# A change to a kernel

A Trainium2 kernel in Tile. Each change is traced through the code before it is run; then its result is given, and at the end why.

## The inputs

From the reference program:

~~~python
kernel_name = 'mk_prb_d4_jaxref_r8_2ae51d'
~~~

The reference program's inputs, by name, type and shape:

~~~text
L0_attn_x: float32 [16, 256, 128]
L0_attn_log_A: float32 [128, 64]
L0_attn_B_param: float32 [128, 64]
L0_attn_C_param: float32 [128, 64]
L0_attn_D_param: float32 [128]
L0_attn_log_dt: float32 [128]
L0_attn_ln_gamma: float32 [128]
L0_attn_ln_beta: float32 [128]
L0_attn_W_out: float32 [128, 128]
L0_attn_b_out: float32 [128]
L0_ffn_ln_scale: float32 [128]
L0_ffn_ln_bias: float32 [128]
L0_ffn_gate_w: float32 [8, 128]
L0_ffn_Wg: float32 [8, 128, 256]
L0_ffn_Wu: float32 [8, 128, 256]
L0_ffn_Wd: float32 [8, 256, 128]
L0_ffn_sWg: float32 [128, 256]
L0_ffn_sWu: float32 [128, 256]
L0_ffn_sWd: float32 [256, 128]
L1_attn_Wq: float32 [128, 128]
L1_attn_Wk: float32 [128, 128]
L1_attn_Wv: float32 [128, 128]
L1_attn_Wo: float32 [128, 128]
L1_attn_bo: float32 [128]
L1_ffn_w_gate: int32 [384, 128]
L1_ffn_w_up: int32 [384, 128]
L1_ffn_w_down: int32 [128, 384]
L2_attn_Wq: float32 [128, 128]
L2_attn_bq: float32 [128]
L2_attn_Wk: float32 [128, 128]
L2_attn_bk: float32 [128]
L2_attn_Wv: float32 [128, 128]
L2_attn_bv: float32 [128]
L2_attn_Wo: float32 [128, 128]
L2_attn_bo: float32 [128]
L2_ffn_w1_w: float32 [512, 128]
L2_ffn_w1_s: float32 [512]
L2_ffn_w2_w: float32 [512, 128]
L2_ffn_w2_s: float32 [512]
L2_ffn_h1_w: float32 [512, 512]
L2_ffn_h1_s: float32 [512]
L2_ffn_h2_w: float32 [512, 512]
L2_ffn_h2_s: float32 [512]
L2_ffn_w3_w: float32 [128, 512]
L2_ffn_w3_s: float32 [128]
L3_attn_Wq: float32 [128, 128]
L3_attn_Wk: float32 [128, 128]
L3_attn_Wv: float32 [128, 128]
L3_attn_Wo: float32 [128, 128]
L3_ffn_cn_w1: float32 [128, 128]
L3_ffn_cn_b1: float32 [128]
L3_ffn_cn_w2: float32 [128, 64]
L3_ffn_cn_b2: float32 [64]
L3_ffn_cn_w3: float32 [64, 32]
L3_ffn_cn_b3: float32 [32]
L3_ffn_cn_w4: float32 [32, 1]
L3_ffn_cn_b4: float32 [1]
L3_ffn_gc_w1: float32 [128, 64]
L3_ffn_gc_b1: float32 [64]
L3_ffn_gc_w2: float32 [64, 32]
L3_ffn_gc_b2: float32 [32]
L3_ffn_gc_w3: float32 [32, 1]
L3_ffn_gc_b3: float32 [1]
L3_ffn_adaptive_range: float32 [1]
~~~

## The kernel

This version passes the check below. Parts that the changes do not touch are left out, as marked.

~~~python
from contextlib import ExitStack, contextmanager
import numpy as np
import concourse.bass as bass
import concourse.tile as tile
from concourse import mybir
from concourse._compat import with_exitstack
F32 = mybir.dt.float32
BF16 = mybir.dt.bfloat16
I32 = mybir.dt.int32
AF = mybir.ActivationFunctionType
ALU = mybir.AluOpType
AX = mybir.AxisListType
PSUM = bass.MemoryType.PSUM
DRAM = bass.MemoryType.DRAM
P = 128
B, S, D = 16, 256, 128
NBLK = 8
NT = 4
E = 8
EPS = 1e-5
ISQ = float(1.0 / np.sqrt(8.0))
NEG = -1e30
HALVES = (range(0, 4), range(4, 8))
SLOTS = 256
# ... lines 25 to 31 stand in the diff
           w1=512, w2=512, h1=2048, h2=2048, w3=512)
PK3 = dict(wq=256, wk=256, wv=128, wo=128, c1=128, c2=64, c3=32, c4=128, g1=64, g2=32, g3=128,
           cb1=1, cb2=1, cb3=1, cb4=1, gb1=1, gb2=1, gb3=1, ar=1)
def columns(spec):
    at, out = 0, {}
    for name, n in spec.items():
        out[name] = slice(at, at + n)
        at += n
    return out, at
@with_exitstack
def program(ctx: ExitStack, tc: tile.TileContext, x, consts, consts0, rows, pk0, w0s, w0e, pk1, pk1i, pk2, pk3, out):
    nc = tc.nc
    cp = ctx.enter_context(tc.tile_pool(name="keep", bufs=1))
    dp = ctx.enter_context(tc.tile_pool(name="dram", bufs=1, space=DRAM))
    psum = {}
    def bank(name):
        return psum["now"].tile([P, 512], F32, tag="ps", name=name)
# ... lines 49 to 51 left out
    def banks(singles, pairs):
        with ExitStack() as st:
            tag = f"{len(psum)}_{singles}"
            psum["now"] = st.enter_context(
                tc.tile_pool(name=f"ps{tag}", bufs=singles, space=PSUM, reuse_waits="tile")
            )
            if pairs:
                psum["pairs"] = st.enter_context(
                    tc.tile_pool(name=f"pp{tag}", bufs=pairs, space=PSUM, reuse_waits="tile")
                )
            psum[tag] = True
            yield
    order = mybir.DependencyInfo(mybir.DependencyClass.NoSync, mybir.DependencyReason.DATA)
    def load(pool, src, spec, name, dt=F32, eng=None, behind=None):
        cols, n = columns(spec)
        t = pool.tile([P, n], dt, tag=name, name=name)
        d = (eng or nc.gpsimd).dma_start(out=t, in_=src)
        if behind:
            tc.add_manual_dep(d.ins, behind.ins.name, order, reason="not ahead of it")
        return {k: t[:, s] for k, s in cols.items()}
    X = [cp.tile([P, NT, D], F32, tag=f"x{i}", name=f"x{i}") for i in range(NBLK)]
# ... lines 73 to 78 stand in the diff
    row = cp.tile([1, 2, D], F32, tag="row", name="row")
    ones = cp.tile([1, P], F32, tag="ones", name="ones")
    nc.vector.memset(ones, 1.0)
    ident = C["ident"]
    xT = [cp.tile([P, 512], F32, tag=f"xT{i}", name=f"xT{i}") for i in range(NBLK)]
    def mm(o, l, r, start=True, stop=True):
        nc.tensor.matmul(o, l, r, start=start, stop=stop)
    def inv_std(pool, mv, n, name):
        v = pool.tile([P, n], F32, tag="rvar", name=f"v_{name}")
        nc.vector.tensor_scalar(v, mv[:, :, 1], EPS, None, ALU.add)
        return inv_sqrt(pool, v, n, name)
    def inv_sqrt(pool, v, n, name):
        r = pool.tile([P, n], F32, tag="rstd", name=name)
        a = pool.tile([P, n], F32, tag="rnew", name=f"n_{name}")
        nc.vector.tensor_scalar(a.bitcast(I32), v.bitcast(I32), 1, None, ALU.logical_shift_right)
        nc.vector.tensor_scalar(r.bitcast(I32), a.bitcast(I32), -1.0, float(0x5F3759DF), ALU.mult, ALU.add)
        for _ in range(3):
            nc.vector.tensor_tensor(a, r, r, ALU.mult)
            nc.vector.scalar_tensor_tensor(a, a, -0.5, v, ALU.mult, ALU.mult)
            nc.vector.scalar_tensor_tensor(r, a, 1.5, r, ALU.add, ALU.mult)
        return r
    def stats(pool, src, mv, name):
        st = pool.tile([P, NT, 6], F32, tag="bst", name=name)
        for t in range(NT):
            nc.vector.bn_stats(st[:, t, :], src[:, t, :])
            nc.vector.bn_aggr(mv[:, t, :], st[:, t, :])
    def normalise(dst, src, mv, r, at):
        for t in range(NT):
            nc.vector.tensor_scalar(
                dst[:, t, :], src[:, t, :], mv[:, at + t, 0:1], r[:, at + t : at + t + 1],
                ALU.subtract, ALU.mult,
            )
    def transpose4(src, name):
        ps = bank(name)
        for t in range(NT):
            nc.tensor.transpose(ps[:, t * P : (t + 1) * P], src[:, t, :], ident)
        return ps
# ... lines 116 to 121 left out
    for n in range(2):
# ... lines 123 to 126 left out
        vals.append(t)
    pick, after, before = (cp.tile([P, n], BF16, tag=k, name=k) for k, n in (("pick", 128), ("after", 64), ("before", 64)))
    for k, t in (("pick", pick), ("after", after), ("before", before)):
        nc.vector.tensor_copy(t, C[k])
    def norm_steps(pool, blocks, layer, into=None):
        n = len(blocks) * NT
        mv = pool.tile([P, n, 2], F32, tag="mvs", name=f"mv{layer}_{blocks[0]}")
        for k, i in enumerate(blocks):
            stats(pool, X[i], mv[:, k * NT : (k + 1) * NT, :], f"st{layer}_{i}")
            yield
        r = inv_std(pool, mv, n, f"r{layer}_{blocks[0]}")
        for k, i in enumerate(blocks):
            t = into(i) if into else pool.tile([P, NT, D], F32, tag="xn", name=f"xn{layer}_{i}")
            normalise(t, X[i], mv, r, k * NT)
            yield
# ... lines 142 to 150 stand in the diff
        W1 = load(cp, pk1, PK1, "pk1", eng=nc.scalar)
        ones2 = wp.tile([P, P], F32, tag="ones2", name="ones2")
        nc.vector.memset(ones2, 1.0)
        sync = mybir.DependencyInfo(mybir.DependencyClass.Sync, mybir.DependencyReason.DATA)
# ... lines 155 to 230 stand in the diff
            V.tensor_reduce(sm, pr, AX.X, ALU.add)
            V.reciprocal(sm, sm)
            V.tensor_tensor(pr, pr, wide(sm), ALU.mult)
            for src, m, oh in ((pr, m1, oh1), (p2, m2, oh2)):
                V.tensor_reduce(m, src, AX.X, ALU.max)
                V.tensor_tensor(oh, src, wide(m), ALU.is_equal)
                V.tensor_tensor(oh, oh, rank, ALU.mult)
                V.tensor_reduce(cm, oh, AX.X, ALU.max)
                V.tensor_tensor(oh, oh, wide(cm), ALU.is_equal)
# ... lines 240 to 309 stand in the diff
            tc.add_to_no_dep_group(f"scatter{hf}", d.ins)
            for z in zeroed[hf]:
                tc.add_manual_dep(d.ins, z.ins.name, sync, reason="zeros before slots")
# ... lines 313 to 356 stand in the diff
                        tensor=kd.tensor, offset=kd.offset + (64 * h + c) * 384,
# ... lines 358 to 363 stand in the diff
            toes[g] = sp.tile([P, 4, 256], F32, tag="blk", name=f"toe{g}", bufs=8)
            src = bass.AP(tensor=kd.tensor, offset=kd.offset + g * 4 * 384, ap=[[1, P], [384, 4], [1, 256]])
            return nc.sync.dma_start(out=toes[g], in_=src)
        def conv(q):
            ps = bank(f"cv{q}")
            for n in range(4):
                toe = toes.pop(4 * q + n)
                for at, k in ((1, 128), (0, 0)):
                    for c in range(4):
                        u = Z[:, at : at + 2, :, 16 * q + 4 * n + c].rearrange("p h b -> p (h b)")
                        mm(
                            ps[32 * c : 32 * c + 32, n * P : (n + 1) * P], u, toe[:, c, k : k + P],
                            n == 0 and at == 1, n == 3 and at == 0,
                        )
            y = sp.tile([P, 4, P], F32, tag="yc", name=f"yc{q}")
            back = bass.AP(tensor=ps.tensor, offset=ps.offset + P - 1, ap=[list(ps.ap[0]), [P, 4], [-1, P]])
            nc.scalar.copy(y, back)
            dst = bass.AP(
                tensor=ycd.tensor, offset=ycd.offset + 16 * q * B * S, ap=[[P, P], [4 * B * S, 4], [1, P]]
            )
            nc.sync.dma_start(out=dst, in_=y)
        def again(i):
            return wp.tile([P, NT, D], F32, tag=f"xn{i}", name=f"xn1_{i}")
        def shared_expert(i):
            h = sp.tile([P, 2, 512], F32, tag="h", name=f"h{i}", bufs=2)
            for c in range(2):
                pg, pu = bank(f"pg{i}_{c}"), bank(f"pu{i}_{c}")
                mm(pg, shared[:, c, :], xT[i])
                mm(pu, shared[:, 2 + c, :], xT[i])
                nc.scalar.activation(h[:, c, :], pg, AF.Silu)
                nc.vector.tensor_tensor(h[:, c, :], h[:, c, :], pu, ALU.mult)
            py = bank(f"py{i}")
            for t in range(NT):
                for c in range(2):
                    mm(py[:, t * P : (t + 1) * P], h[:, c, t * P : (t + 1) * P], shared[:, 4 + c, :], c == 0, c == 1)
# ... lines 399 to 413 stand in the diff
            assert len(scatters[hf]) == 2 * HN
            xs = live.setdefault(k, {})["xs"] = sp.tile([P, SLOTS // P, D], F32, tag="xs", name=f"xs{k}", bufs=8)
            d = nc.sync.dma_start(
                out=xs, in_=XS[hf][j * SLOTS : (j + 1) * SLOTS, :].rearrange("(t p) d -> p t d", p=P)
            )
            for s in scatters[hf]:
                tc.add_manual_dep(d.ins, s.ins.name, sync, reason="slots filled")
            return d
        def turn_slots(k):
            v = live[k]
            ps = bank(f"xsT{k}")
            for t in range(SLOTS // P):
                nc.tensor.transpose(ps[:, t * P : (t + 1) * P], v["xs"][:, t, :], ident)
            v["xT"] = sp.tile([P, SLOTS], F32, tag="xsT", name=f"xsT{k}", bufs=3)
            nc.scalar.copy(v["xT"], ps[:, 0:SLOTS])
        def up_slots(k):
# ... lines 430 to 435 left out
            h = v["h"] = sp.tile([P, 2 * SLOTS], F32, tag="hs", name=f"hs{k}", bufs=3)
            nc.scalar.activation(h, pg, AF.Silu)
            nc.vector.tensor_tensor(h, h, pu, ALU.mult)
        def down_slots(k):
            v, (hf, j) = live.pop(k), jobs[k]
            py = bank(f"sy{k}")
            for t in range(SLOTS // P):
                for c in range(2):
                    o = c * SLOTS + t * P
                    mm(py[:, t * P : (t + 1) * P], v["h"][:, o : o + P], v["w"][:, 4 + c, :], c == 0, c == 1)
            ys = sp.tile([P, SLOTS // P, D], F32, tag="ys", name=f"ys{k}", bufs=3)
            nc.vector.tensor_copy(ys, py[:, 0:SLOTS].rearrange("p (t d) -> p t d", d=D))
            return nc.sync.dma_start(out=YS[hf][j * SLOTS : (j + 1) * SLOTS, :].rearrange("(t p) d -> p t d", p=P), in_=ys)
        fetched = {}
        def fetch_outputs(hf, n):
            for k in range(2):
# ... lines 452 to 458 stand in the diff
            x = X[i][:, n % NT, :]
            for k in range(2):
                m = top[k][:, hf * HN + n : hf * HN + n + 1]
                nc.vector.scalar_tensor_tensor(x, fetched.pop((hf, n, k)), m, x, ALU.mult, ALU.add)
# ... lines 463 to 502 stand in the diff
                    out=yT[:, :, 4 * n : 4 * n + 4, :],
# ... lines 504 to 524 stand in the diff
                if k + AHEAD < NJ:
                    fetch_slots(k + AHEAD)
                if k + 2 < NJ:
                    turn_slots(k + 2)
                if k + 1 < NJ:
                    up_slots(k + 1)
                if k % 2 == 0 and 1 <= k // 2 <= NBLK:
                    mixed(k // 2 - 1)
                stored = down_slots(k)
                n -= 4
                if 0 <= n < 12:
                    combine(0, n)
                    if n == 7:
                        norms.append(norm_steps(sp, (0, 1), 1, again))
# ... lines 539 to 563 left out
    fp = ctx.enter_context(tc.tile_pool(name="work", bufs=2))
    def norm_half(blocks, layer):
        mv = fp.tile([P, 4 * NT, 2], F32, tag="mv", name=f"mv{layer}_{blocks[0]}")
# ... lines 567 to 570 left out
            t = fp.tile([P, NT, D], F32, tag="xn", name=f"xn{layer}_{i}")
# ... lines 572 to 574 left out
    def attention(ap_, kp_, blocks, w, layer, beside=iter(())):
# ... lines 576 to 630 left out
        def maxima(i, bl, step):
            t, name, o = blk[i], f"{layer}_{i}_{bl}", bl * S
            parts, cut = (
# ... lines 634 to 639 left out
            M = t["M", bl]
            sc = [pair(f"sc{step}{n}_{name}") for n in range(2)]
            wide = 128 if step == 2 else 256
# ... lines 643 to 646 left out
            for n in range(2):
                for c, at in parts:
                    nk = 64 * (c + 1)
                    dst = M[:, c, :, 2 * n : 2 * n + 2].rearrange("p t g -> p g t")
                    src = sc[n][:, :, 0 : 2 * wide].rearrange("p g (t k) -> p g t k", t=2)[:, :, :, at : at + nk]
# ... lines 652 to 674 left out
        def weights(i, bl, step):
            t, name = blk[i], f"{layer}_{i}_{bl}"
            parts, cut = (
# ... lines 678 to 683 left out
            E = t["E", bl, step] = ap_.tile([P, 4, 2 * wide], F32, tag=f"E{step}", name=f"E{step}_{name}", bufs=1)
# ... lines 685 to 725 left out
        with tc.manual_schedule(engines={mybir.EngineType.PE, mybir.EngineType.Activation, mybir.EngineType.DVE}):
# ... lines 727 to 760 left out
    with tc.tile_pool(name="l1w", bufs=1) as wp:
# ... lines 762 to 766 left out
        with banks(2, 3), tc.tile_pool(name="l1a", bufs=2) as sp:
            cTs = attention(sp, wp, range(NBLK), W1, 1, rest())
        with banks(8, 0), tc.tile_pool(name="l1", bufs=2, reuse_waits="tile") as sp:
# ... lines 770 to 788 left out
    with banks(8, 0), tc.tile_pool(name="l2w", bufs=1) as wp, tc.tile_pool(name="l2", bufs=2) as sp:
# ... lines 790 to 811 left out
            m = sp.tile([P, 2, S], F32, tag="m2", name=f"m2_{i}")
# ... lines 813 to 832 left out
        for blocks in HALVES:
            norm_half(blocks, 2)
            for i in blocks:
# ... lines 836 to 857 left out
                po = bank(f"po2_{i}")
# ... lines 859 to 866 left out
    with tc.tile_pool(name="l3w", bufs=1) as wp:
# ... lines 868 to 875 left out
        with banks(2, 3), tc.tile_pool(name="l3a", bufs=2) as sp:
# ... lines 877 to 879 left out
        with banks(8, 0), tc.tile_pool(name="l3", bufs=2, reuse_waits="tile") as sp:
            for blocks in HALVES:
# ... lines 882 to 898 left out
                base = sp.tile([P, 8], F32, tag="base", name=f"base_{b0}")
# ... lines 900 to 922 left out
                for n, i in enumerate(blocks):
                    po = bank(f"po3_{i}")
# ... lines 925 to 931 left out
def pack(spec, parts, dtype=np.float32):
# ... lines 933 to 938 left out
def constants():
    i = np.arange(P)
    twist = np.zeros((P, P), np.float32)
    for to, of, sign in ((0, 64, 1), (32, 96, -1), (64, 0, -1), (96, 32, 1)):
# ... lines 943 to 945 left out
    return pack(CONST, dict(
        ident=np.eye(P),
# ... lines 948 to 952 left out
        after=np.where(np.arange(64)[None, :] > (i % 64)[:, None], NEG, 0.0),
        before=np.where(np.arange(64)[None, :] < (i % 64)[:, None], NEG, 0.0),
    )), pack(CONST0, dict(
        fine=np.broadcast_to(15 - np.arange(16), (P, 16)),
        coarse=np.broadcast_to(240 - 16 * np.arange(16), (P, 16)),
        rank=np.broadcast_to(8 - np.arange(8), (P, 8)),
        upper=i[:, None] < i[None, :],
        fills=np.broadcast_to(SLOTS * np.arange(8), (P, 8)),
        lower=np.broadcast_to((np.arange(E)[None, :] < np.arange(E)[:, None]).reshape(1, -1), (P, E * E)),
        tileno=np.broadcast_to(np.arange(TILES), (P, TILES)),
        rowno=i[:, None],
    ))
def per_partition(v, rows=P):
    return np.asarray(v).reshape(-1, rows).T
def across(v, n=P):
    v = np.asarray(v).reshape(1, -1)
    return np.broadcast_to(v, (n, v.shape[1]))
# ... lines 970 to 984 left out
def layout(v):
    a0 = {k[8:]: a for k, a in v.items() if k.startswith("L0_attn_")}
# ... lines 987 to 993 left out
    ex = np.zeros((P, E + 1, 6, 128), np.float32)
    for e in range(E + 1):
        g, u, d = (f0["sWg"], f0["sWu"], f0["sWd"]) if e == 0 else (f0["Wg"][e - 1], f0["Wu"][e - 1], f0["Wd"][e - 1])
        ex[:, e, 0:2] = np.asarray(g).reshape(P, 2, 128)
        ex[:, e, 2:4] = np.asarray(u).reshape(P, 2, 128)
        ex[:, e, 4:6] = np.asarray(d).reshape(2, P, 128).transpose(1, 0, 2)
    rows = np.stack([np.asarray(b) for b in (a1["bo"], a2["bo"])])[None]
    col = lambda b: np.asarray(b).reshape(-1, 1)
    consts, consts0 = constants()
    return {
        "x": np.asarray(a0["x"]).reshape(B * S, D),
        "consts": consts,
        "consts0": consts0,
        "rows": rows,
# ... lines 1008 to 1014 stand in the diff
        "w0e": ex[:, 1:].transpose(1, 0, 2, 3).reshape(E * P, -1),
        "pk1": pack(PK1, dict(wq=headed(a1["Wq"]), wk=headed(a1["Wk"]), wv=paired(a1["Wv"]), wo=a1["Wo"])),
        "pk1i": pack(PK1I, dict(
            gate=np.asarray(f1["w_gate"]).T, up=np.asarray(f1["w_up"]).T, down=chunked(np.asarray(f1["w_down"]).T),
        ), np.int32),
        "pk2": pack(PK2, dict(
            wq=np.asarray(a2["Wq"]).T, wk=np.asarray(a2["Wk"]).T, wv=np.asarray(a2["Wv"]).T, wo=np.asarray(a2["Wo"]).T,
            bq=col(a2["bq"]), bk=col(a2["bk"]), bv=col(a2["bv"]),
            s1=per_partition(f2["w1_s"]), s2=per_partition(f2["w2_s"]), t1=per_partition(f2["h1_s"]),
            t2=per_partition(f2["h2_s"]), s3=across(f2["w3_s"]),
            w1=np.asarray(f2["w1_w"]).T, w2=np.asarray(f2["w2_w"]).T,
            h1=chunked(np.asarray(f2["h1_w"]).T), h2=chunked(np.asarray(f2["h2_w"]).T), w3=chunked(np.asarray(f2["w3_w"]).T),
        )),
        "pk3": pack(PK3, dict(
            wq=headed(np.asarray(a3["Wq"]).T), wk=headed(np.asarray(a3["Wk"]).T), wv=paired(np.asarray(a3["Wv"]).T),
# ... lines 1030 to 1036 left out
def kernel(**inputs):
# ... lines 1038 to 1041 left out
    for name, a in layout(inputs).items():
        a = np.ascontiguousarray(a)
        arrays[f"in_{name}"] = a
        args.append(nc.dram_tensor(f"in_{name}", a.shape, mybir.dt.from_np(a.dtype), kind="ExternalInput").ap())
    args.append(nc.dram_tensor("out_0", (B * S, D), F32, kind="ExternalOutput").ap())
# ... lines 1047 to 1050 left out
~~~

## The check

Each version is built for the chip and then run in the instruction-level simulator with its race detector on. The run must end, and the outputs must be finite and agree with the reference within bounds. A version can fail by a data race, a semaphore race, a deadlock, NaN or inf, wrong values, a read of memory that it has not written, or a refusal by the build. The simulator fills memory that was never written with NaN and refuses most reads of bytes that still belong to an earlier tile. Tile gives a tile its slot at its first write; tiles of one tag take their slots in the order in which the code first writes them, while other ready work may be reordered; a deadlock over slots is found when the kernel is built. The race detector takes semaphore waits and drains, with what follows from them, as order. Queue order serves between TensorE's matmuls and transposes, except in the row-tile case below; on another engine it does not order a compute instruction's write after an earlier compute instruction's read, whatever the distance. It also counts as data races, when nothing orders them, two engines on one PSUM bank and 32-partition quadrant, reads included; two matmuls from different row tiles of one tiling mode into one bank and quadrant; and two Pool instructions in which different Q7 cores both read or both write the same 16 partitions, the cores being counted from each operand's start partition. A wait on an engine's compute instruction covers its earlier compute instructions. Most reads of SBUF or PSUM bytes last written under another tensor's name are refused, padding included.

## Change 1, to the kernel above

~~~diff
--- before.py
+++ after.py
@@ -25,7 +25,7 @@
 TILES = B * S // SLOTS + E - 1
 CONST = dict(ident=128, bones=128, twist=128, hmask=2, hone=2, pick=128, after=64, before=64)
 CONST0 = dict(fine=16, coarse=16, rank=8, upper=128, fills=8, lower=64, tileno=TILES, rowno=1)
-PK0 = dict(log_a=64, bpar=64, cpar=64, log_dt=64, dpar=32, lns=1, lnb=1, gate=8, gamma=128, beta=128, wout=128, bout=128)
+PK0 = dict(log_a=64, bpar=64, cpar=64, log_dt=64, dpar=32, lns=1, lnb=1, gate=8, gamma=1, beta=1, wout=128, bout=128)
 PK1 = dict(wq=256, wk=256, wv=128, wo=128)
 PK1I = dict(gate=384, up=384, down=384)
 PK2 = dict(wq=128, wk=128, wv=128, wo=128, bq=1, bk=1, bv=1, s1=4, s2=4, t1=4, t2=4, s3=128,
@@ -73,6 +73,10 @@
     xv = x.rearrange("(i n p) d -> i p n d", p=P, n=NT)
     ov = out.rearrange("(i n p) d -> i p n d", p=P, n=NT)
     xin = [nc.sync.dma_start(out=X[0], in_=xv[0])]
+    early = ctx.enter_context(ExitStack())
+    wp = early.enter_context(tc.tile_pool(name="l0w", bufs=1))
+    W0 = load(wp, pk0, PK0, "pk0", eng=nc.scalar)
+    W0.update(load(wp, consts0, CONST0, "consts0", eng=nc.scalar))
     C = load(cp, consts, CONST, "consts", eng=nc.scalar)
     for i in range(1, NBLK):
         xin.append(nc.sync.dma_start(out=X[i], in_=xv[i]))
@@ -142,9 +146,7 @@
             ps = transpose4(t, f"xnT{layer}_{i}")
             nc.scalar.copy(xT[i], ps)
             yield
-    with banks(8, 0), tc.tile_pool(name="l0w", bufs=1) as wp, tc.tile_pool(name="l0", bufs=2) as sp:
-        W0 = load(wp, pk0, PK0, "pk0", eng=nc.scalar)
-        W0.update(load(wp, consts0, CONST0, "consts0", eng=nc.scalar))
+    with early, banks(8, 0), tc.tile_pool(name="l0", bufs=2) as sp:
         shared = wp.tile([P, 6, 128], F32, tag="shared", name="shared")
         nc.scalar.dma_start(out=shared.rearrange("p a b -> p (a b)"), in_=w0s)
         nc.scalar.dma_start(out=row, in_=rows)
@@ -155,76 +157,94 @@
         Z = wp.tile([P, 3, B, D], F32, tag="Z", name="Z")
         zero = Z[:, 0]
         nc.vector.memset(zero, 0.0)
-        XS, YS, zeroed = [], [], []
+        XS, YS, fills, zeroed = [], [], [], [[], []]
         for hf in range(2):
             XS.append(dp.tile([TILES * SLOTS, D], F32, tag=f"XS{hf}", name=f"XS{hf}"))
             YS.append(dp.tile([TILES * SLOTS, D], F32, tag=f"YS{hf}", name=f"YS{hf}"))
             flat = XS[hf].rearrange("(p n) d -> p n d", p=P)
             n = TILES * SLOTS // P
-            zeroed.append([
-                nc.sync.dma_start(out=flat[:, k : min(k + B, n), :], in_=zero[:, 0 : min(B, n - k), :]) for k in range(0, n, B)
-            ])
-            for z in zeroed[hf]:
-                tc.add_manual_dep(z.ins, xin[-1].ins.name, sync, reason="inputs first")
+            fills.append([(flat[:, k : min(k + B, n), :], zero[:, 0 : min(B, n - k), :]) for k in range(0, n, B)])
         HN = NBLK // 2 * NT
         N = NBLK * NT
         scatters = [[], []]
-        def prepare():
-            xn = [wp.tile([P, NT, D], F32, tag=f"xn{i}", name=f"xn{i}") for i in range(NBLK)]
-            logits = sp.tile([P, N, E], F32, tag="logits", name="logits", bufs=1)
-            small = lambda name, hf, *shape: sp.tile([P, *shape], F32, tag=name, name=f"{name}_{hf}")
-            made = []
-            for hf, blocks in enumerate(HALVES):
-                mv = small("mv0", hf, HN, 2)
-                for n, i in enumerate(blocks):
-                    stats(sp, X[i], mv[:, n * NT : (n + 1) * NT, :], f"st0_{i}")
-                r = inv_std(sp, mv, HN, f"r0_{hf}")
-                r1, off = (small(k, hf, HN) for k in ("r1", "off"))
-                nc.vector.tensor_tensor(r1, r, r, ALU.mult)
-                nc.vector.tensor_tensor(r1, r1, mv[:, :, 1], ALU.mult)
-                nc.vector.tensor_scalar(r1, r1, EPS, None, ALU.add)
-                r1 = inv_sqrt(sp, r1, HN, f"r1_{hf}n")
-                nc.vector.tensor_tensor(r1, r1, r, ALU.mult)
-                nc.vector.scalar_tensor_tensor(off, mv[:, :, 0], -1.0, r1, ALU.mult, ALU.mult)
-                made.append((mv, r))
-                for n, i in enumerate(blocks):
-                    ps = bank(f"zT{i}")
-                    for t in range(NT):
-                        k = n * NT + t
-                        z = Z[:, 1 + t % 2, 2 * i + t // 2, :]
-                        nc.scalar.activation(z, X[i][:, t, :], AF.Identity, bias=off[:, k : k + 1], scale=r1[:, k : k + 1])
-                        nc.tensor.transpose(ps[:, t * P : (t + 1) * P], z, ident)
-                    rT = sp.tile([P, 512], F32, tag="rT", name=f"rT{i}")
-                    nc.scalar.activation(rT, ps, AF.Identity, bias=W0["lnb"], scale=W0["lns"])
-                    lg = bank(f"lg{i}")
-                    for t in range(NT):
-                        mm(lg[:, t * E : (t + 1) * E], rT[:, t * P : (t + 1) * P], W0["gate"])
-                    nc.vector.tensor_copy(
-                        logits[:, i * NT : (i + 1) * NT, :], lg[:, 0 : NT * E].rearrange("p (t e) -> p t e", e=E)
-                    )
-            for i in range(NBLK):
-                affine(i)
-            return xn, made, logits
-        def normalised(xn, made):
-            for i in range(NBLK):
-                mv, r = made[i // 4]
-                normalise(xn[i], X[i], mv, r, i % 4 * NT)
-                ps = transpose4(xn[i], f"xnT{i}")
-                nc.scalar.copy(xT[i], ps)
-        def affine(i):
-            z = Z[:, 1:3, 2 * i : 2 * i + 2, :]
-            for k, op in (("gamma", ALU.mult), ("beta", ALU.add)):
-                nc.vector.tensor_tensor(z, z, W0[k].unsqueeze(1).unsqueeze(1).to_broadcast([P, 2, 2, D]), op)
-        def route(logits):
-            red = lambda name, bufs=1: sp.tile([P, N], F32, tag=name, name=name, bufs=bufs)
-            full = lambda name, bufs=1: sp.tile([P, N, E], F32, tag=name, name=name, bufs=bufs)
-            wide = lambda a: a.unsqueeze(2).to_broadcast([P, N, E])
-            half = lambda a: a.rearrange("p (f n) e -> p f n e", f=2)
-            rank = W0["rank"].unsqueeze(1).to_broadcast([P, N, E])
+        xn = [wp.tile([P, NT, D], F32, tag=f"xn{i}", name=f"xn{i}") for i in range(NBLK)]
+        small = lambda name, hf, *shape: sp.tile([P, *shape], F32, tag=name, name=f"{name}_{hf}")
+        V = nc.vector
+        mvs, lgs = {}, {}
+        def clear(hf):
+            for o, i in fills[hf]:
+                zeroed[hf].append(nc.sync.dma_start(out=o, in_=i))
+        def spread(hf, ns):
+            if hf not in mvs:
+                mvs[hf] = small("mv0", hf, HN, 2)
+            for n in ns:
+                stats(sp, X[HALVES[hf][n]], mvs[hf][:, n * NT : (n + 1) * NT, :], f"st0_{hf}{n}")
+        def scales(hf):
+            mv = mvs[hf]
+            v = small("rv0", hf, 2, HN)
+            V.tensor_scalar(v[:, 0], mv[:, :, 1], EPS, None, ALU.add)
+            V.scalar_tensor_tensor(v[:, 1], v[:, 0], EPS, mv[:, :, 1], ALU.mult, ALU.add)
+            r = inv_sqrt(sp, v.rearrange("p a n -> p (a n)"), 2 * HN, f"r0_{hf}")
+            r, r1 = r[:, 0:HN], r[:, HN : 2 * HN]
+            off, offz, rho = (small(k, hf, HN) for k in ("off", "offz", "rho"))
+            V.scalar_tensor_tensor(off, mv[:, :, 0], -1.0, r, ALU.mult, ALU.mult)
+            V.scalar_tensor_tensor(offz, mv[:, :, 0], -1.0, r1, ALU.mult, ALU.mult)
+            V.tensor_tensor(rho, v[:, 0], r, ALU.mult)
+            V.tensor_tensor(rho, rho, r1, ALU.mult)
+            mvs[hf] = (mv, r, r1, off, offz, rho)
+        def rows_by_act(dst, src, r, off, k):
+            nc.scalar.activation(dst, src, AF.Identity, bias=off[:, k : k + 1], scale=r[:, k : k + 1])
+        def plain(hf, n, by_act):
+            i = HALVES[hf][n]
+            mv, r, _, off, _, _ = mvs[hf]
+            if by_act:
+                for t in range(NT):
+                    rows_by_act(xn[i][:, t, :], X[i][:, t, :], r, off, n * NT + t)
+            else:
+                normalise(xn[i], X[i], mv, r, n * NT)
+        def turned(hf, n):
+            i = HALVES[hf][n]
+            ps = transpose4(xn[i], f"xnT{i}")
+            nc.scalar.copy(xT[i], ps)
+        def bare(hf, n):
+            i = HALVES[hf][n]
+            _, _, r1, _, off, _ = mvs[hf]
+            for t in range(NT):
+                rows_by_act(Z[:, 1 + t % 2, 2 * i + t // 2, :], X[i][:, t, :], r1, off, n * NT + t)
+        def router(hf, n):
+            i = HALVES[hf][n]
+            if hf not in lgs:
+                lgs[hf] = small("logits", hf, HN, E)
+            lg = bank(f"lg{i}")
+            for t in range(NT):
+                mm(lg[:, t * E : (t + 1) * E], xT[i][:, t * P : (t + 1) * P], gates[:, 0])
+            ks = slice(n * NT, (n + 1) * NT)
+            V.tensor_tensor(
+                lgs[hf][:, ks, :], lg[:, 0 : NT * E].rearrange("p (t e) -> p t e", e=E),
+                mvs[hf][5][:, ks].unsqueeze(2).to_broadcast([P, NT, E]), ALU.mult,
+            )
+        gates = wp.tile([P, 2, E], F32, tag="gates", name="gates")
+        level = wp.tile([P, E], F32, tag="level", name="level")
+        def gate_parts():
+            for k, n in enumerate(("lns", "lnb")):
+                V.tensor_scalar(gates[:, k], W0["gate"], W0[n], None, ALU.mult)
+            ps = bank("level")
+            mm(ps[:, 0:E], ones2, gates[:, 1])
+            V.tensor_copy(level, ps[:, 0:E])
+        slots = cp.tile([P, 2, 2, HN], I32, tag="slots", name="slots")
+        top = [cp.tile([P, N], F32, tag=f"m{k}", name=f"m{k}") for k in range(2)]
+        rows_of = wp.tile([P, 2, TILES], I32, tag="rows", name="rows")
+        def route(hf):
+            red = lambda name: sp.tile([P, HN], F32, tag=name, name=f"{name}{hf}", bufs=1)
+            full = lambda name: sp.tile([P, HN, E], F32, tag=name, name=f"{name}{hf}", bufs=1)
+            per_e = lambda name, *shape: sp.tile([P, *shape], F32, tag=name, name=f"{name}{hf}", bufs=1)
+            wide = lambda a: a.unsqueeze(2).to_broadcast([P, HN, E])
+            rank = W0["rank"].unsqueeze(1).to_broadcast([P, HN, E])
+            logits = lgs[hf]
+            m1, m2 = (m[:, hf * HN : (hf + 1) * HN] for m in top)
             mx, sm, cm = red("mx"), red("sm"), red("cm")
-            m1, m2 = (cp.tile([P, N], F32, tag=k, name=k) for k in ("m1", "m2"))
             pr, p2, oh1, oh2, both = full("pr"), full("p2"), full("oh1"), full("oh2"), full("both")
-            V = nc.vector
+            V.tensor_tensor(logits, logits, level.unsqueeze(1).to_broadcast([P, HN, E]), ALU.add)
             V.tensor_reduce(mx, logits, AX.X, ALU.max)
             V.tensor_tensor(pr, logits, wide(mx), ALU.subtract)
             nc.scalar.activation(pr, pr, AF.Exp)
@@ -240,70 +260,63 @@
                 if src is pr:
                     V.scalar_tensor_tensor(p2, oh, -2.0, pr, ALU.mult, ALU.add)
             V.tensor_tensor(both, oh1, oh2, ALU.add)
-            small = lambda name, *shape: sp.tile([P, 2, *shape], F32, tag=name, name=name, bufs=1)
-            per = small("per", E)
-            V.tensor_reduce(per, half(both).rearrange("p f n e -> p f e n"), AX.X, ALU.add)
-            tot = bank("tot")
-            mm(tot[:, 0 : 2 * E], ones2, per.rearrange("p f e -> p (f e)"))
-            pos = bank("pos")
+            per = per_e("per", E)
+            V.tensor_reduce(per, both.rearrange("p n e -> p e n"), AX.X, ALU.add)
+            tot = bank(f"tot{hf}")
+            mm(tot[:, 0:E], ones2, per)
+            pos = bank(f"pos{hf}")
             flat = both.rearrange("p n e -> p (n e)")
-            mm(pos[:, 0 : N * E], W0["upper"], flat)
-            mm(pos[:, N * E : 2 * N * E], ones2, flat)
-            run = [half(full(f"run{k}")) for k in range(2)]
-            V.memset(run[0][:, :, 0:1, :], 0.0)
+            mm(pos[:, 0 : HN * E], W0["upper"], flat)
+            mm(pos[:, HN * E : 2 * HN * E], ones2, flat)
+            run = [full(f"run{k}") for k in range(2)]
+            V.memset(run[0][:, 0:1, :], 0.0)
             V.tensor_copy(
-                run[0][:, :, 1:HN, :],
-                pos[:, N * E : 2 * N * E].rearrange("p (f n e) -> p f n e", f=2, e=E)[:, :, 0 : HN - 1, :],
+                run[0][:, 1:HN, :],
+                pos[:, HN * E : 2 * HN * E].rearrange("p (n e) -> p n e", e=E)[:, 0 : HN - 1, :],
             )
             k = 1
             while k < HN:
-                V.tensor_copy(run[1][:, :, 0:k, :], run[0][:, :, 0:k, :])
-                V.tensor_tensor(run[1][:, :, k:HN, :], run[0][:, :, k:HN, :], run[0][:, :, 0 : HN - k, :], ALU.add)
+                V.tensor_copy(run[1][:, 0:k, :], run[0][:, 0:k, :])
+                V.tensor_tensor(run[1][:, k:HN, :], run[0][:, k:HN, :], run[0][:, 0 : HN - k, :], ALU.add)
                 run.reverse()
                 k *= 2
-            cmp, tl, st, en = small("cmp", E, 8), small("tl", E), small("st", E), small("en", E)
-            V.tensor_copy(per, tot[:, 0 : 2 * E].rearrange("p (f e) -> p f e", f=2))
+            cmp, tl, st, en = per_e("cmp", E, 8), per_e("tl", E), per_e("st", E), per_e("en", E)
+            V.tensor_copy(per, tot[:, 0:E])
             V.tensor_tensor(
-                cmp, per.unsqueeze(3).to_broadcast([P, 2, E, 8]),
-                W0["fills"].unsqueeze(1).unsqueeze(1).to_broadcast([P, 2, E, 8]), ALU.is_gt,
+                cmp, per.unsqueeze(2).to_broadcast([P, E, 8]), W0["fills"].unsqueeze(1).to_broadcast([P, E, 8]), ALU.is_gt
             )
             V.tensor_reduce(tl, cmp, AX.X, ALU.add)
             V.tensor_tensor(
-                cmp, tl.unsqueeze(2).to_broadcast([P, 2, E, E]),
-                W0["lower"].rearrange("p (a b) -> p a b", a=E).unsqueeze(1).to_broadcast([P, 2, E, E]), ALU.mult,
+                cmp, tl.unsqueeze(1).to_broadcast([P, E, E]), W0["lower"].rearrange("p (a b) -> p a b", a=E), ALU.mult
             )
             V.tensor_reduce(st, cmp, AX.X, ALU.add)
             V.tensor_tensor(en, st, tl, ALU.add)
             base = full("base")
             V.tensor_scalar(st, st, float(SLOTS), None, ALU.mult)
-            V.tensor_tensor(half(base), run[0], st.unsqueeze(2).to_broadcast([P, 2, HN, E]), ALU.add)
-            V.tensor_tensor(base, base, pos[:, 0 : N * E].rearrange("p (n e) -> p n e", e=E), ALU.add)
-            si = cp.tile([P, 2, N], I32, tag="slots", name="slots")
+            V.tensor_tensor(base, run[0], st.unsqueeze(1).to_broadcast([P, HN, E]), ALU.add)
+            V.tensor_tensor(base, base, pos[:, 0 : HN * E].rearrange("p (n e) -> p n e", e=E), ALU.add)
             for k, oh in enumerate((oh1, oh2)):
                 V.tensor_tensor(oh, oh, base, ALU.mult)
                 V.tensor_reduce(cm, oh, AX.X, ALU.add)
-                last = V.tensor_copy(si[:, k, :], cm)
-            which, te = small("which", TILES, E), small("te", TILES)
+                V.tensor_copy(slots[:, hf, k, :], cm)
+            which, te = per_e("which", TILES, E), per_e("te", TILES)
             V.tensor_tensor(
-                which, en.unsqueeze(2).to_broadcast([P, 2, TILES, E]),
-                W0["tileno"].unsqueeze(1).unsqueeze(3).to_broadcast([P, 2, TILES, E]), ALU.is_le,
+                which, en.unsqueeze(1).to_broadcast([P, TILES, E]),
+                W0["tileno"].unsqueeze(2).to_broadcast([P, TILES, E]), ALU.is_le,
             )
             V.tensor_reduce(te, which, AX.X, ALU.add)
             V.tensor_scalar(te, te, float(E - 1), float(P), ALU.min, ALU.mult)
-            V.tensor_scalar(te, te, W0["rowno"], None, ALU.add)
-            ri = wp.tile([P, 2, TILES], I32, tag="rows", name="rows")
-            V.tensor_copy(ri, te)
+            V.tensor_copy(rows_of[:, hf, :], te)
             V.tensor_tensor(sm, m1, m2, ALU.add)
             V.tensor_scalar(sm, sm, EPS, None, ALU.add)
             V.reciprocal(sm, sm)
             V.tensor_tensor(m1, m1, sm, ALU.mult)
             V.tensor_tensor(m2, m2, sm, ALU.mult)
-            return (m1, m2), si, ri, last
         def at_rows(idx):
             return bass.IndirectOffsetOnAxis(ap=idx, axis=0)
         def scatter(hf, n, k):
             d = nc.gpsimd.indirect_dma_start(
-                out=XS[hf][:, :], out_offset=at_rows(slots[:, k, hf * HN + n : hf * HN + n + 1]),
+                out=XS[hf][:, :], out_offset=at_rows(slots[:, hf, k, n : n + 1]),
                 in_=xn[HALVES[hf][n // NT]][:, n % NT, :], in_offset=None,
             )
             tc.declare_no_dep(d.ins, group=f"scatter{hf}", reason="different slots")
@@ -313,44 +326,47 @@
             scatters[hf].append(d)
         kd = dp.tile([P, 384], F32, tag="kd", name="kd")
         kt = wp.tile([P, 2, 16, 16], F32, tag="kt", name="kt")
-        def lag_weights():
+        nc.gpsimd.memset(kt, 0.0)
+        parts = {}
+        def lag_rates():
             rate, cb, dt = (wp.tile([P, 64], F32, tag=k, name=k) for k in ("rate", "cb", "dt"))
             nc.scalar.activation(dt, W0["log_dt"], AF.Exp)
-            nc.vector.tensor_scalar(rate, W0["log_a"], 80.0, None, ALU.min)
+            V.tensor_scalar(rate, W0["log_a"], 80.0, None, ALU.min)
             nc.scalar.activation(rate, rate, AF.Exp)
-            nc.vector.scalar_tensor_tensor(rate, rate, -1.0, dt, ALU.mult, ALU.mult)
-            nc.vector.tensor_scalar(rate, rate, NEG, None, ALU.max)
-            nc.vector.tensor_tensor(cb, W0["bpar"], dt, ALU.mult)
-            nc.vector.tensor_tensor(cb, cb, W0["cpar"], ALU.mult)
-            parts = {}
+            V.scalar_tensor_tensor(rate, rate, -1.0, dt, ALU.mult, ALU.mult)
+            V.tensor_scalar(rate, rate, NEG, None, ALU.max)
+            V.tensor_tensor(cb, W0["bpar"], dt, ALU.mult)
+            V.tensor_tensor(cb, cb, W0["cpar"], ALU.mult)
+            parts.update(rate=rate, cb=cb)
+        def lag_powers():
             for k in ("fine", "coarse"):
                 t = parts[k] = sp.tile([P, 64, 16], F32, tag="h", name=f"lag_{k}", bufs=2)
-                nc.vector.tensor_tensor(
-                    t, rate.unsqueeze(2).to_broadcast([P, 64, 16]), W0[k].unsqueeze(1).to_broadcast([P, 64, 16]), ALU.mult
+                V.tensor_tensor(
+                    t, parts["rate"].unsqueeze(2).to_broadcast([P, 64, 16]),
+                    W0[k].unsqueeze(1).to_broadcast([P, 64, 16]), ALU.mult,
                 )
                 nc.scalar.activation(t, t, AF.Exp)
+        def lag_states():
             t = parts["coarse"]
-            nc.vector.tensor_tensor(t, t, cb.unsqueeze(2).to_broadcast([P, 64, 16]), ALU.mult)
-            nc.gpsimd.memset(kt, 0.0)
-            nc.sync.dma_start(out=kd[:, 256:384], in_=zero[:, 0, :])
-            return parts
-        def lag_sums(parts):
-            ps = [bank(f"lag{h}") for h in range(2)]
+            V.tensor_tensor(t, t, parts["cb"].unsqueeze(2).to_broadcast([P, 64, 16]), ALU.mult)
+        lagps = []
+        def lag_sums():
+            lagps.extend(bank(f"lag{h}") for h in range(2))
             for k in range(16):
                 for c in range(4):
                     for h in range(2):
                         r = slice(64 * h, 64 * h + 64)
                         mm(
-                            ps[h][32 * c : 32 * c + 16, 16 * k : 16 * k + 16], parts["coarse"][r, 4 * k + c, :],
+                            lagps[h][32 * c : 32 * c + 16, 16 * k : 16 * k + 16], parts["coarse"][r, 4 * k + c, :],
                             parts["fine"][r, 4 * k + c, :],
                         )
+        kf = sp.tile([P, 2 * P], F32, tag="kf", name="kf", bufs=1)
+        def lag_rows():
             for h in range(2):
                 for c in range(4):
                     r = slice(32 * c, 32 * c + 16)
-                    nc.vector.tensor_copy(kt[r, h], ps[h][r, 0:256].rearrange("p (k b) -> p k b", b=16))
-            nc.vector.tensor_tensor(
-                kt[:, :, :, 15], kt[:, :, :, 15], W0["dpar"].rearrange("p (h k) -> p h k", h=2), ALU.add
-            )
+                    V.tensor_copy(kt[r, h], lagps[h][r, 0:256].rearrange("p (k b) -> p k b", b=16))
+            V.tensor_tensor(kt[:, :, :, 15], kt[:, :, :, 15], W0["dpar"].rearrange("p (h k) -> p h k", h=2), ALU.add)
             for h in range(2):
                 for c in range(4):
                     dst = bass.AP(
@@ -358,6 +374,28 @@
                         ap=[[16, 16], [4 * 384, 16], [1, 16]],
                     )
                     nc.sync.dma_start(out=dst, in_=kt[32 * c : 32 * c + 16, h])
+        level0 = wp.tile([P, 2, D], F32, tag="level0", name="level0")
+        mix = wp.tile([P, D], F32, tag="mix", name="mix")
+        def lag_levels():
+            kb = sp.tile([P, 2 * P], F32, tag="kb", name="kb", bufs=1)
+            nc.sync.dma_start(out=kb, in_=kd[:, 0 : 2 * P])
+            nc.scalar.copy(kf, bass.AP(tensor=kb.tensor, offset=kb.offset + 2 * P - 1, ap=[list(kb.ap[0]), [-1, 2 * P]]))
+            wb = sp.tile([P, D], F32, tag="wb", name="wb", bufs=1)
+            V.tensor_scalar(wb, W0["wout"], W0["beta"], None, ALU.mult)
+            V.tensor_scalar(mix, W0["wout"], W0["gamma"], None, ALU.mult)
+            ps = bank("lagd")
+            for h in range(2):
+                mm(ps[:, h * D : (h + 1) * D], kf[:, h * P : (h + 1) * P], wb)
+            g = sp.tile([P, 2, D], F32, tag="kb", name="lagd", bufs=1)
+            nc.scalar.copy(g, ps[:, 0 : 2 * D].rearrange("p (h d) -> p h d", h=2))
+            ps = bank("level0")
+            for h in range(2):
+                for k, (w, at) in enumerate(((W0["upper"], h), (ident, h), (ones2, 0))[0 : 2 + h]):
+                    mm(ps[:, h * D : (h + 1) * D], w, g[:, at], k == 0, k == 1 + h)
+            V.tensor_tensor(
+                level0, ps[:, 0 : 2 * D].rearrange("p (h d) -> p h d", h=2),
+                W0["bout"].unsqueeze(1).to_broadcast([P, 2, D]), ALU.add,
+            )
         ycd = dp.tile([P, B * S], F32, tag="ycd", name="ycd")
         toes = {}
         def toeplitz(g):
@@ -399,15 +437,19 @@
             xf = X[i].rearrange("p t d -> p (t d)")
             nc.vector.tensor_tensor(xf, xf, py, ALU.add)
         jobs = [(hf, j) for hf in range(2) for j in range(TILES)]
-        live = {}
+        live, experts = {}, {}
         def fetch_weights(k):
             hf, j = jobs[k]
             w = live.setdefault(k, {})
             t = sp.tile([P, 8, 128], F32, tag="blk", name=f"we{k}", bufs=8)
             w["w"] = t[:, 0:6, :]
-            nc.gpsimd.indirect_dma_start(
-                out=w["w"].rearrange("p a b -> p (a b)"), out_offset=None, in_=w0e[:, :],
-                in_offset=at_rows(rows_of[:, hf, j : j + 1]),
+            if j == 0:
+                _, experts[hf] = nc.values_load_multi_w_load_instructions(
+                    rows_of[0:1, hf, :], engines=[mybir.EngineType.SP], min_val=0, max_val=(E - 1) * P,
+                    skip_runtime_bounds_check_because="an expert's number, at most the last one's, times 128",
+                )
+            nc.sync.dma_start(
+                out=w["w"].rearrange("p a b -> p (a b)"), in_=w0e[bass.ds(experts[hf][j], P), :]
             )
         def fetch_slots(k):
             hf, j = jobs[k]
@@ -452,7 +494,7 @@
                 y = fetched[hf, n, k] = cp.tile([P, D], F32, tag="yk", name=f"yk{hf}_{n}_{k}", bufs=12)
                 nc.gpsimd.indirect_dma_start(
                     out=y, out_offset=None, in_=YS[hf][:, :],
-                    in_offset=at_rows(slots[:, k, hf * HN + n : hf * HN + n + 1]),
+                    in_offset=at_rows(slots[:, hf, k, n : n + 1]),
                 )
         def combine(hf, n):
             i = HALVES[hf][n // NT]
@@ -463,40 +505,75 @@
         def mixed(i):
             po = bank(f"po0_{i}")
             for t in range(NT):
-                mm(po[:, t * P : (t + 1) * P], yT[:, t % 2, 2 * i + t // 2, :], W0["wout"], t == 0, t == NT - 1)
+                mm(po[:, t * P : (t + 1) * P], yT[:, t % 2, 2 * i + t // 2, :], mix, t == 0, t == NT - 1)
             xf = X[i].rearrange("p t d -> p (t d)")
             nc.vector.tensor_tensor(xf, xf, po, ALU.add)
-        parts = lag_weights()
-        lag_sums(parts)
-        xn, made, logits = prepare()
-        for g in range(8):
-            toeplitz(g)
-        for q in range(2):
-            conv(q)
-        top, slots, rows_of, routed = route(logits)
-        normalised(xn, made)
-        inside = TILES - 6
-        early = 2 * HN - inside
-        second = [(n, k) for n in range(HN) for k in range(2)]
         AHEAD = 6
         NJ = len(jobs)
+        ordered = {mybir.EngineType.PE, mybir.EngineType.Activation, mybir.EngineType.DVE, mybir.EngineType.SP}
+        with tc.manual_schedule(engines=ordered):
+            nc.sync.dma_start(out=kd[:, 256:384], in_=zero[:, 0, :])
+            clear(0)
+            lag_rates()
+            spread(0, (0, 1))
+            lag_powers()
+            spread(0, (2, 3))
+            scales(0)
+            lag_states()
+            gate_parts()
+            lag_sums()
+            plain(0, 0, True)
+            plain(0, 2, False)
+            plain(0, 1, True)
+            plain(0, 3, False)
+            for n in (0, 2, 1, 3):
+                turned(0, n)
+            for n in (0, 2, 1, 3):
+                router(0, n)
+            spread(1, range(4))
+            lag_rows()
+            for g in range(8):
+                toeplitz(g)
+            clear(1)
+            scales(1)
+            for n in range(4):
+                bare(0, n)
+            route(0)
+            for n in range(4):
+                bare(1, n)
         for n in range(HN):
             for k in range(2):
                 scatter(0, n, k)
-        for nk in second[:early]:
-            scatter(1, *nk)
-        ordered = {mybir.EngineType.PE, mybir.EngineType.Activation, mybir.EngineType.DVE, mybir.EngineType.SP}
+        def mix_in(q):
+            for g in range(4 * q + 8, min(4 * q + 12, 32)):
+                toeplitz(g)
+            conv(q)
+        def share(q):
+            V.tensor_tensor(X[q], X[q], xn[q], ALU.add)
+            x4 = X[q].rearrange("p (b h) d -> p b h d", b=2)
+            V.tensor_tensor(x4, x4, level0.unsqueeze(1).to_broadcast([P, 2, 2, D]), ALU.add)
+            shared_expert(q)
         with tc.manual_schedule(engines=ordered):
-            for q in range(NBLK):
-                for g in range(4 * q + 8, min(4 * q + 12, 32)):
-                    blocks_in = toeplitz(g)
-                add = nc.vector.tensor_tensor(X[q], X[q], xn[q], ALU.add)
-                if q == 0:
-                    tc.add_manual_dep(add.ins, routed.ins.name, order, reason="slots first")
-                nc.vector.tensor_tensor(X[q], X[q], W0["bout"].unsqueeze(1).to_broadcast([P, NT, D]), ALU.add)
-                shared_expert(q)
-                if q + 2 < 8:
-                    conv(q + 2)
+            mix_in(0)
+            for n in range(4):
+                plain(1, n, n % 2 == 0)
+                turned(1, n)
+                if n > 0:
+                    router(1, n - 1)
+            mix_in(1)
+            router(1, 3)
+            lag_levels()
+            mix_in(2)
+            share(0)
+            route(1)
+        for n in range(HN):
+            for k in range(2):
+                scatter(1, n, k)
+        with tc.manual_schedule(engines=ordered):
+            for q in range(1, NBLK):
+                share(q)
+                if q + 2 < NBLK:
+                    mix_in(q + 2)
             yT = wp.tile([P, 2, B, P], F32, tag="Z", name="yT")
             for n in range(4):
                 nc.sync.dma_start(
@@ -504,21 +581,16 @@
                     in_=ycd.rearrange("d (h b t) -> d h b t", h=2, b=B)[:, :, 4 * n : 4 * n + 4, :],
                 )
         with tc.manual_schedule(engines=ordered | {mybir.EngineType.Pool}):
-            for k in range(4):
+            for k in range(AHEAD):
                 fetch_weights(k)
-            for k in range(AHEAD):
-                d = fetch_slots(k)
-                if k == 0:
-                    tc.add_manual_dep(d.ins, blocks_in.ins.name, order, reason="Toeplitz blocks first")
+                fetch_slots(k)
             for k in range(2):
                 turn_slots(k)
             up_slots(0)
             norms = []
             for k in range(NJ):
-                if k < inside:
-                    scatter(1, *second[early + k])
-                if k + 4 < NJ:
-                    fetch_weights(k + 4)
+                if k + AHEAD < NJ:
+                    fetch_weights(k + AHEAD)
                 n = k - TILES - 1
                 if 0 <= n < 12:
                     fetch_outputs(0, n)
@@ -1008,7 +1080,7 @@
         "pk0": pack(PK0, dict(
             log_a=states(a0["log_A"]), bpar=states(a0["B_param"]), cpar=states(a0["C_param"]),
             log_dt=states(np.broadcast_to(col(a0["log_dt"]), (P, 64))), dpar=direct(a0["D_param"]), lns=col(f0["ln_scale"]), lnb=col(f0["ln_bias"]), gate=np.asarray(f0["gate_w"]).T,
-            gamma=across(a0["ln_gamma"]), beta=across(a0["ln_beta"]), wout=np.asarray(a0["W_out"]).T,
+            gamma=col(a0["ln_gamma"]), beta=col(a0["ln_beta"]), wout=np.asarray(a0["W_out"]).T,
             bout=across(a0["b_out"]),
         )),
         "w0s": ex[:, 0].reshape(P, -1),
~~~

### Trace

1. Hunks in order.
- `PK0`: `gamma`, `beta` become one column; `layout` packs them with `col`.
- Pool `l0w` opens before the `consts` load, under `early`.
- Zero fills move into `clear`; the "inputs first" edges go.
- `prepare`, `normalised`, `affine` give way to `spread`, `scales`, `plain`, `turned`, `bare`, `router`, `gate_parts`.
- `route(hf)` works per half, `HN` = 16; `slots` is `[P,2,2,HN]`; `rowno` is no longer added.
- Lag code is split; new `kf`, `level0`, `mix`, `lag_levels` (tags `kb`, `wb`; banks `lagd`, `level0`).
- `fetch_weights` uses register loads and an SP DMA; prefetch depth goes from 4 to 6 on tag `blk`.
- Schedule: four manual blocks, scatters between them.

2. Pool order. `wp` opens after `cp` and `dp`. `with early, banks(8, 0), ...` exits `l0`, the banks, then `early`: last opened, first closed.

3. Scales. Old `r1` = r / sqrt(r²·var + EPS), with r² = 1/(var+EPS). This equals 1/sqrt(var + EPS·(var+EPS)), and `v[:, 1]` = `v[:, 0]`·EPS + var is that argument. `rho` = v0·r·r1 = r1/r, since v0·r = 1/r. Tags `rstd`, `off`, `offz`, `rho`, `mv0` have 2 slots and two tiles, one per half.

4. Router. Old logits: Σ_d (z·lns + lnb)·gate with z = xn·rho per token. New: `lg` = xTᵀ·(gate·lns), times `rho` per partition and column `ks`, plus `level` = column sums of gate·lnb through `ones2`. The two agree. `turned` writes `xT[i]` before `router` reads it; the multiply has one PSUM input.

5. Are gamma and beta folded rightly? The convolution is per channel, so gamma moves into `mix` = wout·gamma along partition d. The beta term at token s is beta_d · Σ_{l≤s} K_d[l]. In `conv`, `toe[p,c,j]` = kd[d][p+j], and the output is reversed, so t = 127−j. With k = 128 the index is p+255−t, giving kd[255−lag]; columns 256–383 are the zeros for negative lag. `kf` reverses `kd[:, 0:256]`, so `kf[d,l]` = K[l]. `lagd` gives g[l,h] = Σ_d K[d,128h+l]·beta·wout. `upper[k,m]` = k<m sums l<s and `ident` adds l = s; for h = 1, `ones2` on `g[:, 0]` adds the whole first half. `share` views t as (b, h), matching `Z[:, 1 + t % 2, 2 * i + t // 2]`.

6. `level0` bank flags. h = 0: start on k = 0, stop on k = 1, columns 0–127. h = 1 starts afterwards and clears the bits only; per the Trainium skill, "PSUM — Partial Sum Buffer", the data stays, and matmuls complete in program order, so group 0 is finished by then.

7. Tag `kb`, one slot, two tiles of 1024 bytes. Does `g` wait on something behind it? The only reader of `kb` is the ScalarE copy into `kf`, earlier than the copy into `g` on that engine. `kd` columns 0–255 are written by `lag_rows`, 256–383 by the first DMA of block one. No cycle forms.

8. Who writes before the reads? `zero` is set before block one. `Z[:, 1:3]`: `bare(0, ·)` and `bare(1, ·)` cover batches 0–15 before `conv(0)`. `scatter` reads `zeroed[hf]` after `clear(hf)` filled it, so the Sync edges "zeros before slots" exist. `xn` of half 1 is written in block two before `scatter(1, ·)`. `plain`, `spread` and `bare` read `X[q]` before `share(q)` alters it. `top` halves are written by `route(hf)` before `combine`. `slots[:, hf, k, n : n + 1]` is the same index on write, scatter and gather.

9. Tag `h`, 2 slots: `lag_fine`, `lag_coarse` are released after `lag_sums`; `h0` is first written in `share(0)`, much later.

10. Tag `blk`, 8 slots, Toeplitz phase. Block one loads 0–7. `mix_in(0)` issues 8–11 before `conv(0)`. Does SP block? `toe8` waits for the matmuls of `conv(0)` on `toe0`, which read `Z` and `toe0` only, nothing behind on SP. The `ycd` store of `conv(0)` follows toe 8–11 and waits on TensorE and ScalarE. `mix_in(5)` loads 28–31; `mix_in(6)`, `mix_in(7)` load none. All 32 are popped.

11. Tag `blk`, weight phase. `we0`–`we5` follow `conv(7)`. Trip 0 fetches `we6`: 7 live, `down_slots(0)` frees `we0`. Trip 1 fetches `we7`; trip 2 fetches `we8` into the slot of `we0`. Trip k's fetch needs `down_slots(k−2)`, whose inputs are earlier on SP. `xs` has the same 6 ahead on 8 slots. NJ = 46; the last fetch is 45 at trip 39.

12. Indices. `TILES` = 16+7 = 23. One half has 2048 tokens × 2 = 4096 slots, at most 16+7 tiles; one expert holds at most 2048 = 8 tiles, the length of `fills`. `te` = min(·,7)·128 ≤ 896, equal on all partitions since `tot` comes from `ones2`; row 0 suffices, and `ds(896, 128)` ends at row 1024 of `w0e`.

13. Registers. Do the loaded values fit on SP? Half 0 loads 23 at k = 0, the last used at trip 16; half 1 loads 23 at k = 23, trip 17. In written order, which the manual block fixes for SP, the lifetimes do not overlap, so the peak is 23 plus address temporaries. On the register count the Trainium skill does not say. The load names `rows_of` as an operand, written by `route(hf)` two blocks earlier, a tracked read after write.

14. PSUM, 8 banks, one tag. Block one in order: level, lag0, lag1, four `xnT`, `lg0`, then `lg2` reuses level, `lg1` reuses lag0 if slots rotate. The readers of lag0 are in `lag_rows`, placed on VectorE after all four `router` multiplies. Is that a cycle? `lg1`'s multiply would wait on its matmul, which waits for a bank. The scheduler takes slots from the free pool: `level` and the `xnT` banks are released by then, so at most lag0, lag1 and a few others are live. The lines of `banks` with `reuse_waits="tile"` name no fixed rotation. Each lag row tile keeps its own bank `lagps[h]`.

15. Space. Added: `kf`, `kb` 1 KiB each, `wb`, `mix` 0.5 each, `level0` 1 KiB. Removed: `rT` 4 KiB, 1 KiB of `pk0`, half of seven `full` tiles. No growth.

16. Removed waits. "inputs first", "slots first" and "Toeplitz blocks first" ordered work for speed; the data edges remain. `fetch_slots` keeps `assert len(scatters[hf]) == 2 * HN`, met because all 32 scatters of both halves precede block four.

17. Weighing. No certain fault shows in the printed lines. The open risks are a slot deadlock at step 14 and a register refusal at step 13, both resting on the builder. The riskiest new access is the register-offset read of `w0e`, closed by `V.tensor_scalar(te, te, float(E - 1), float(P), ALU.min, ALU.mult)`. The forecast is a pass.

Verdict before the run: it passes the check (chance of passing: 70 in 100).

### Result

The version passed the check.

## Why change 1 passed

A near version read memory that it had not written, or went out of bounds:

~~~text
RuntimeError: Attempt to read data for sbuf tensor kt_148 (id: 52) accessed memory that's partially uninitialized
~~~

From that version to this one:

~~~diff
--- before.py
+++ after.py
@@ -327,4 +327,5 @@
         kd = dp.tile([P, 384], F32, tag="kd", name="kd")
         kt = wp.tile([P, 2, 16, 16], F32, tag="kt", name="kt")
+        nc.gpsimd.memset(kt, 0.0)
         parts = {}
         def lag_rates():
~~~

The tile most exposed is `kt`, shape `[P, 2, 16, 16]`. The change splits the lag code and moves the clearing of `kt` out of `lag_weights` to just after its allocation.

`lag_rows` copies into `kt[r, h]` with `r = slice(32 * c, 32 * c + 16)`. For c = 0 to 3 that writes partitions 0–15, 32–47, 64–79 and 96–111, which is 64 of 128. The next line, `V.tensor_tensor(kt[:, :, :, 15], kt[:, :, :, 15], W0["dpar"]...)`, reads all 128 partitions.

Partitions 16–31, 48–63, 80–95 and 112–127 have one earlier writer, `nc.gpsimd.memset(kt, 0.0)`. The near version lacks that line, and its run stopped on `kt_148` being "partially uninitialized". The message names the tensor and not the instruction. The `dpar` add is the only printed read that reaches those partitions, because the DMAs to `kd` read only `kt[32 * c : 32 * c + 16, h]`.

The rule comes from the check and the message: most reads of bytes the kernel never wrote are refused, even where the result goes unused. The kernel before the change was protected by the same memset inside `lag_weights`.

By the code, the sums on the unwritten partitions never reach `kd`, so outputs on a chip would likely be unaffected; not run.

The trace in hindsight. The forecast rested on steps 3–8 and 10–12, whose numbers recount, with one exception. Step 3 gives tag `rstd` two tiles, but `norm_steps(sp, (0, 1), 1, again)` later takes a further `rstd` tile from the same pool through `inv_std`. No step names `kt`: step 8 asks who writes before each read, yet skips the moved memset.

Step 15 says "half of seven `full` tiles"; there are eight: `pr`, `p2`, `oh1`, `oh2`, `both`, `run0`, `run1`, `base`.

Step 16 says the scatters are "all 32 scatters of both halves"; each half has 16 × 2 = 32, so 64 in all.

Step 13 says `rows_of` is written two blocks before the register load. That holds for `route(1)` in block two; `route(0)` stands in block one, three blocks before.

Steps 13 and 14 rested on builder behaviour: the register count and the reuse of banks. The pass settles both for the build: no refusal, no slot deadlock. Step 11 relied in part on the left-out lines of `up_slots`.

To carry over. When a change splits a function and moves a memset, list the partitions that the later writes cover and compare them with the widest read of that tile. A full 128-partition VectorE operation that reads the tile, as the `dpar` add does, after 16-row slice copies still needs the other partitions written ahead of it, as the clearing line does.
